# A change to a kernel

A Trainium2 kernel in raw Bass. Each change is traced through the code before it is run; then its result is given, and at the end why.

## The inputs

The reference program's inputs, by name, type and shape:

~~~text
x: float32 [1250, 1024]
src: int32 [20000]
dst: int32 [20000]
edge_type_8: int32 [20000]
L0_gnn_rms_w: float32 [1024]
L0_gnn_W_down: float32 [1024, 256]
L0_gnn_Wl: float32 [256, 256]
L0_gnn_Wr: float32 [256, 256]
L0_gnn_att: float32 [4, 64]
L0_gnn_W_up: float32 [256, 1024]
L1_gnn_W: float32 [1024, 1024]
L1_gnn_a: float32 [1, 2048]
L2_gnn_weight: float32 [8, 1024, 1024]
L2_gnn_root: float32 [1024, 1024]
L2_gnn_bias: float32 [1024]
L2_gnn_w_gate: float32 [2048, 1024]
L2_gnn_b_gate: float32 [1024]
L3_gnn_W: float32 [1024, 1024]
L3_gnn_b: float32 [1024]
~~~

## The kernel

This version passes the check below. Parts that the changes do not touch are left out, as marked.

~~~python
import concourse.bass as bass
from concourse import mybir
from contextlib import ExitStack
F32 = mybir.dt.float32
F32R = mybir.dt.float32r
F16 = mybir.dt.float16
I32 = mybir.dt.int32
ALU = mybir.AluOpType
ACT = mybir.ActivationFunctionType
AX = mybir.AxisListType
P = 128
N = 1250
D = 1024
E = 20000
NT = -(-N // P)
NP = NT * P
TAIL = N - (NT - 1) * P
KD = D // P
HALF = 512
R = 8
HID, H, DH = 256, 4, 64
HK = HID // P
EP = 125
EC = E // EP
G = 4
U = 4
# ... lines 27 to 32 stand in the diff
LN_EPS = 1e-5
class Phase(ExitStack):
    def __init__(self, nc):
        super().__init__()
        self.nc, self.sems = nc, []
        self.callback(self.clear)
    def sem(self, name):
        self.sems.append(self.nc.alloc_semaphore(name))
        return self.sems[-1]
    def clear(self):
        self.nc.clear_and_free_semaphores(self.sems)
        self.nc.all_engine_barrier()
class Count:
    def __init__(self, sem):
        self.sem, self.n = sem, 0
    def up(self, instruction, by=1):
# ... lines 49 to 51 left out
class LayerNormRelu:
    def __init__(self, ctx, nc, tag, ps, src_tiles=None):
        def sem(name):
            return ctx.sem(f"{tag}_{name}")
        def sb(name, shape, dt):
            return ctx.enter_context(nc.sbuf_tensor(f"{tag}_{name}", shape, dt))
        self.nc, self.ps = nc, ps
# ... lines 59 to 76 left out
    def part_hi(self, act, b):
        for half in range(2):
# ... lines 79 to 81 left out
            self.nc.scalar.activation(self.hi[:, b % 2, 4 * half:4 * half + 4, :].rearrange("p k n -> p (k n)"),
                                      self.ps[2 * (b % 2) + half][:, :], ACT.Copy).then_inc(self.hi_ready, 1)
# ... lines 84 to 104 left out
class Norm:
# ... lines 106 to 117 left out
    def vector(self, dve):
# ... lines 119 to 122 left out
        self.nc.vector.scalar_tensor_tensor(out=self.shift[:, :], in0=self.mv[:, :, 0], scalar=-1.0, in1=self.rstd[:, :],
                                            op0=ALU.mult, op1=ALU.mult).then_inc(self.s_ready, 1)
# ... lines 125 to 128 left out
def act_h(nc, act, ln, X, s, b):
    if b >= 2:
        act.wait_ge(ln.turned, 2 * (b - 2) + 2)
    nc.scalar.activation(ln.h[:, b % 2, :], X[:, b, :], ACT.Relu, bias=s.shift[:, b:b + 1],
                         scale=s.rstd[:, b:b + 1]).then_inc(ln.h_ready, 1)
class Weights:
    def __init__(self, ctx, nc, tag, dram, width=D):
        def sem(name):
            return ctx.sem(f"{tag}_{name}")
# ... lines 138 to 149 left out
    def part_hi(self, act, k):
        act.wait_ge(self.loaded[k % 2], 16 * (k // 2 + 1))
        self.nc.scalar.activation(self.hi[:, k, :], self.stage[:, k % 2, :], ACT.Copy).then_inc(self.hi_out, 1)
# ... lines 153 to 156 left out
def row_broadcast(dram_row, width):
    return dram_row.rearrange("(a n) -> a n", a=1).to_broadcast([P, width])
def edge_phase(nc, a, t, cst, X, ps, keep, st):
    with Phase(nc) as ctx:
        def sb(name, shape, dt=F32):
            return ctx.enter_context(nc.sbuf_tensor("e_" + name, shape, dt))
        def sem(name):
            return ctx.sem("e_" + name)
        ident, tri, ones_w = cst["ident"], cst["tri"], cst["weigh"]
        ln = LayerNormRelu(ctx, nc, "n0", ps)
        st.begin(ctx, "s0")
        wd = Weights(ctx, nc, "wd", a["L0_gnn_W_down"], HID)
# ... lines 169 to 182 stand in the diff
        slot_i, slot = sb("slot_i", [P, G], I32), sb("slot", [P, G])
        live = sb("live", [P, 1])
        key = [sb(f"key{q}", [P, EC + G]) for q in range(2)]
# ... lines 186 to 188 left out
        krow = [sb(f"krow{q}", [P, CE]) for q in range(2)]
        eq = [sb(f"eq{q}", [P, G, CE], F16) for q in range(2)]
        eqd = [sb(f"eqd{q}", [P, G, P], F16) for q in range(2)]
        mult = [sb(f"mult{q}", [P, G]) for q in range(2)]
        lead = [sb(f"lead{q}", [P, G]) for q in range(2)]
        row_f = [sb(f"row_f{q}", [P, G]) for q in range(2)]
# ... lines 195 to 203 stand in the diff
        s_w, s_edges, s_rms = sem("w_in"), sem("edges_in"), sem("rms_in")
        s_xtail = sem("x_tail_zero")
        s_zero, s_cleared = sem("zero_ready"), [sem("pairs_cleared"), sem("typed_cleared")]
        s_rms_done = sem("wd_scaled")
        s_ss, s_ms, s_rr, s_rrms = sem("sumsq"), sem("meansq"), sem("rroot"), sem("rrms")
        s_xd, s_xdT, s_xdhi, s_xdlo, s_xlmm, s_xl = (sem(n) for n in (
            "xd_ready", "xd_turned", "xd_hi", "xd_lo", "lr_done", "xlr_ready"))
        s_wl_hi, s_wl_lo = sem("wlr_hi_out"), sem("wlr_lo_out")
# ... lines 212 to 217 stand in the diff
        s_put, s_self_put = sem("pairs_put"), sem("self_loops_put")
        s_free, s_landed, s_begun = sem("gathered_read"), sem("puts_landed"), sem("gather_begun")
# ... lines 220 to 235 stand in the diff
            for b in range(NT):
                rows = P if b < NT - 1 else TAIL
                if b == NT - 1:
                    sp.wait_ge(s_xtail, 1)
                sp.dma_start(X[0:rows, b, :], a["x"][b * P:b * P + rows, :]).then_inc(s_x[b], 16)
            with nc.allow_non_contiguous_dma(reason="1024 scales, one per partition and tile"):
                sp.dma_start(rms[:, :], a["L0_gnn_rms_w"].rearrange("(k p) -> p k", p=P)).then_inc(s_rms, 16)
            for j, w in enumerate(("L0_gnn_Wl", "L0_gnn_Wr")):
# ... lines 244 to 260 stand in the diff
            nc.gpsimd.iota(slot_i[:, :], pattern=[[P, G]], base=0, channel_multiplier=1).then_inc(s_iota, 1)
            pool.wait_ge(s_tab[0], 16 * NT)
            pool.wait_ge(s_tab[1], 16 * NT)
            def gather(i, u):
                n = U * i + u
                pool.wait_ge(s_idx, n + 1)
                pool.wait_ge(s_free, n + 1)
                nc.gpsimd.sem_inc(s_begun, 1)
                for j in range(G):
                    pool.indirect_dma_start(out=gl[u % U][:, j, :], out_offset=None, in_=xl_dram[:, :],
                                            in_offset=bass.IndirectOffsetOnAxis(ap=idx_s[u % U][:, j:j + 1], axis=0)).then_inc(s_gl[u % U], 16)
                    pool.indirect_dma_start(out=gr[u % U][:, j, :], out_offset=None, in_=xr_dram[:, :],
                                            in_offset=bass.IndirectOffsetOnAxis(ap=idx_d[u % U][:, j:j + 1], axis=0)).then_inc(s_gr[u % U], 16)
            def put(i, u, first=False):
                n = U * i + u
                pool.wait_ge(s_pay, n + 1)
                if not first:
                    pool.wait_ge(s_put, n * 16 * G)
                nc.gpsimd.sem_inc(s_landed, 1)
                for j in range(G):
                    pool.indirect_dma_start(out=pairs[:, :], out_offset=bass.IndirectOffsetOnAxis(ap=pair_idx[u % 2][:, j:j + 1], axis=0),
                                            in_=pay[u % 2][:, j, :], in_offset=None, compute_op=ALU.add).then_inc(s_put, 16)
            for u in range(U - 1):
                gather(0, u)
            pool.wait_ge(s_self_put, 16 * NT)
            nc.gpsimd.sem_inc(s_landed, 1)
            gather(0, U - 1)
            put(0, 0, first=True)
            with pool.Fori(0, CH // U - 1) as i:
                for u in range(U):
                    gather(i, u + U)
                    put(i, u + 1)
# ... lines 293 to 299 stand in the diff
                act.wait_ge(s_xtail, 2)
                act.dma_start(tile[0:EP, 0:EC], a[name].rearrange("(p c) -> p c", c=EC)).then_inc(s_edges, 16)
            act.wait_ge(s_rms, 16)
# ... lines 303 to 312 stand in the diff
                if b < NT:
                    act_h(nc, act, ln, X, st, b)
                    act.wait_ge(ln.h_ready, b + 1)
# ... lines 316 to 319 left out
                if 0 <= b - 2 < NT:
# ... lines 321 to 325 left out
                    nc.scalar.activation(xd[:, c % 2, :], ps[(4, 7)[c % 2]][:, 0:HID], ACT.Copy, scale=rrms[:, c:c + 1]).then_inc(s_xd, 1)
                if 0 <= b - 3 < NT:
                    c = b - 3
                    act.wait_ge(s_xlmm, c + 1)
                    if c >= 2:
# ... lines 331 to 337 stand in the diff
                    if c >= 2:
                        act.wait_ge(s_xlmm, c - 1)
                    nc.scalar.activation(xd_hi[:, c % 2, :, :].rearrange("p k n -> p (k n)"), ps[5][:, 0:HID], ACT.Copy).then_inc(s_xdhi, 1)
            def keys_out(n, q):
                act.wait_ge(s_krow, n + 1)
# ... lines 343 to 351 stand in the diff
            def link(ins):
                chain.up(ins)
                dve.wait_ge(s_chain, chain.n)
            link(nc.vector.memset(X[:, NT - 1, :], 0.0))
            nc.vector.sem_inc(s_xtail, 1)
# ... lines 357 to 359 left out
            nc.vector.sem_inc(s_xtail, 1)
            nc.vector.memset(zero[:, :], 0.0).then_inc(s_zero, 1)
            for b in range(NT):
                dve.wait_ge(s_x[b], 16)
# ... lines 364 to 369 stand in the diff
                nc.vector.tensor_scalar(wd.stage[:, k % 2, :], wd.stage[:, k % 2, :], rms[:, k:k + 1], None, ALU.mult).then_inc(s_rms_done, 1)
                wd.part_lo(dve, k)
            dve.wait_ge(s_wl_hi, 1)
# ... lines 373 to 376 left out
            link(nc.vector.tensor_scalar(node_f[:, :], node_f[:, :], float(NP + 1), None, ALU.mult))
# ... lines 378 to 380 left out
            link(nc.vector.tensor_scalar(spill[0][:, :], slot[:, :], float(NP * NP), None, ALU.add))
            link(nc.vector.tensor_scalar(spill[1][:, :], slot[:, :], float(R * NP * NP), None, ALU.add))
            dve.wait_ge(s_edges, 48)
            link(nc.vector.scalar_tensor_tensor(out=key[0][:, 0:EC], in0=dst[:, 0:EC], scalar=float(NP), in1=src[:, 0:EC], op0=ALU.mult, op1=ALU.add))
            link(nc.vector.scalar_tensor_tensor(out=key[1][:, 0:EC], in0=typ[:, :], scalar=float(NP), in1=src[:, 0:EC], op0=ALU.mult, op1=ALU.add))
            link(nc.vector.scalar_tensor_tensor(out=key[1][:, 0:EC], in0=key[1][:, 0:EC], scalar=float(NP), in1=dst[:, 0:EC], op0=ALU.mult, op1=ALU.add))
            for q in range(2):
                link(nc.vector.memset(key[q][:, EC:EC + G], 0.0))
                sp_all = spill[q][:, :].unsqueeze(1).to_broadcast([P, CH, G])
                k3, r3 = (v[q][:, 0:EC].rearrange("p (c g) -> p c g", g=G) for v in (key, rel))
                link(nc.vector.tensor_tensor(r3, k3, sp_all, ALU.subtract))
                link(nc.vector.tensor_scalar(rel[q][:, :], rel[q][:, :], live[:, 0:1], None, ALU.mult))
                link(nc.vector.tensor_tensor(k3, r3, sp_all, ALU.add))
                link(nc.vector.tensor_copy(kcol[q][:, :], key[q][:, 0:G]))
# ... lines 395 to 405 stand in the diff
                if b < NT:
                    ln.part_lo(dve, b)
                    dve.wait_ge(s_ss, b + 1)
                    nc.vector.tensor_scalar(meansq[:, b:b + 1], sumsq[:, b:b + 1], 1.0 / D, 1e-6, ALU.mult, ALU.add).then_inc(s_ms, 1)
                    dve.wait_ge(s_rr, b + 1)
                    nc.vector.reciprocal(rrms[:, b:b + 1], rroot[:, b:b + 1]).then_inc(s_rrms, 1)
                if 0 <= b - 2 < NT:
                    c = b - 2
                    dve.wait_ge(s_xdhi, c + 1)
                    nc.vector.tensor_tensor(xd_lo[:, c % 2, :, :].rearrange("p k n -> p (k n)"), ps[5][:, 0:HID],
# ... lines 416 to 418 left out
            for u in range(U - 1):
                nc.vector.tensor_copy(idx_s[u][:, :], src[:, u * G:(u + 1) * G])
                link(nc.vector.tensor_copy(idx_d[u][:, :], dst[:, u * G:(u + 1) * G]))
                nc.vector.sem_inc(s_idx, 1)
            before = chain.n
            nc.vector.sem_inc(s_eq, 2)
            nc.vector.sem_inc(s_free, U)
            def chunk(i, u, at):
                steps = [0]
                def step(ins):
                    ins.then_inc(s_chain, 1)
                    steps[0] += 1
                    dve.wait_ge(s_chain, at + steps[0])
                n = U * i + u
                cols = bass.ds(n * G, G)
                after = bass.ds(n * G + G, G)
                ahead = bass.ds(n * G + (U - 1) * G, G)
# ... lines 436 to 441 stand in the diff
                    for g in range(G):
                        ins = nc.vector.tensor_scalar(eq[q][:, g, :], krow[q][:, :], key[q][:, bass.ds(n * G + g, 1)], None, ALU.is_equal)
                    step(ins)
                    diagonal = eq[q][:, :, :].rearrange("p g (c e) -> p (g c) e", e=P)[:, 0:G * G:G + 1, :]
                    nc.vector.tensor_tensor(eqd[q][:, :, :], diagonal, tri[:, :].unsqueeze(1).to_broadcast([P, G, P]), ALU.mult).then_inc(s_eq, 1)
# ... lines 447 to 472 stand in the diff
                    assert got == per, got
        @block.tensor
        def _(pe):
            pe.wait_ge(wd.lo_out, KD)
            pe.wait_ge(s_wl_lo, 1)
            for b in range(NT + 3):
                if b < NT:
                    ln.turn(pe, ident[:, :], b)
                if 0 <= b - 1 < NT:
# ... lines 482 to 484 left out
                    ln.product(pe, c, wd.hi, wd.lo, [ps[(4, 7)[c % 2]][:, 0:HID]], HID)
# ... lines 486 to 493 left out
                if 0 <= b - 3 < NT:
                    c = b - 3
                    pe.wait_ge(s_xdlo, c + 1)
                    if c >= 1:
                        pe.wait_ge(s_xl, c)
# ... lines 499 to 503 left out
            nc.tensor.sem_inc(s_mult, 2)
            with pe.Fori(0, CH) as i:
                pe.wait_ge(s_keys, i + 1)
                for q in range(2):
                    pe.wait_ge(s_krow_out, 2 * i + 2)
                    for g in range(G):
                        last = nc.tensor.transpose(ps[q][:, g * P:(g + 1) * P],
                                                   kcol[q][:, g:g + 1].to_broadcast([P, P]), ident[:, :])
# ... lines 512 to 520 left out
def pair_phase(nc, a, t, cst, X, ps, keep, st):
    with Phase(nc) as ctx:
        def sb(name, shape, dt=F32):
            return ctx.enter_context(nc.sbuf_tensor("p_" + name, shape, dt))
        def sem(name):
            return ctx.sem("p_" + name)
# ... lines 527 to 550 left out
        keep_xl, mult8, idx8 = keep["xl"], keep["mult8"], keep["idx8"]
# ... lines 552 to 554 left out
        def _(sp):
            sp.dma_start(wu[:, :, :], a["L0_gnn_W_up"].rearrange("(k p) n -> p k n", p=P)).then_inc(s_w, 16)
            for b in range(NT):
                if b >= 2:
                    sp.wait_ge(s_row_free, b - 1)
                sp.dma_start(row[b % 2][:, :, :], rows_dram[b * P * NP:(b + 1) * P * NP, :].rearrange("(p n) w -> p n w", p=P)).then_inc(s_row[b % 2], 16)
# ... lines 561 to 568 left out
        def _(pool):
            for n in range(NT * H):
# ... lines 571 to 574 left out
                ins = nc.gpsimd.tensor_tensor(lg[:, n % LG, :].unsqueeze(2), row[b % 2][:, :, 1 + h:2 + h], ninv[b % 2][:, :].unsqueeze(2), ALU.mult)
                ins.then_inc(s_lg, 1)
                if h == H - 1:
                    pool.wait_ge(s_lg, n + 1)
                    nc.gpsimd.sem_inc(s_row_free, 1)
        @block.vector
        def _(dve):
            chain = Count(s_chain)
            def link(ins):
                chain.up(ins)
                dve.wait_ge(s_chain, chain.n)
# ... lines 586 to 592 left out
            def finish(b):
                dve.wait_ge(s_head, H * (b + 1))
# ... lines 595 to 597 left out
                nc.vector.tensor_tensor(agg[:, :].rearrange("p (h d) -> p h d", d=DH), sums[:, :, 0:DH],
                                        iden[:, :].unsqueeze(2).to_broadcast([P, H, DH]), ALU.mult).then_inc(s_norm, 1)
# ... lines 600 to 604 left out
            def least_one(b):
# ... lines 606 to 609 left out
                nc.vector.sem_inc(s_least, 1)
            def invert(b):
# ... lines 612 to 614 left out
                nc.vector.scalar_tensor_tensor(out=ninv[u][:, :], in0=least[:, :], scalar=-2.0, in1=ninv[u][:, :],
                                               op0=ALU.add, op1=ALU.mult).then_inc(s_inv, 1)
            def mask(n):
# ... lines 618 to 621 left out
                nc.vector.tensor_scalar(neg[:, b, h:h + 1], top[:, b, h:h + 1], -1.0, None, ALU.mult).then_inc(s_neg, 1)
            def weigh(n):
# ... lines 624 to 626 left out
                nc.vector.tensor_tensor(pc[:, n % 2, :], lg[:, n % LG, :], cnt[n // H % 2][:, :], ALU.mult).then_inc(s_pc, 1)
# ... lines 628 to 646 left out
        def _(act):
            act.wait_ge(s_w, 16)
            nc.scalar.activation(wu_hi[:, :, :], wu[:, :, :], ACT.Copy).then_inc(s_whi, 1)
            def evac(n):
                for c, (k0, kn) in enumerate(CUTS):
# ... lines 652 to 654 left out
                    nc.scalar.activation(pT[:, n % 2, k0:k0 + kn, :].rearrange("p k n -> p (k n)"), ps[(3 * n + c) % 4][:, 0:kn * P], ACT.Copy).then_inc(s_pT, 1)
            def agg_hi_out(b):
# ... lines 657 to 659 left out
                nc.scalar.activation(agg_hi[:, :, :].rearrange("p k n -> p (k n)"), ps[5][:, 0:HID], ACT.Copy).then_inc(s_ahi, 1)
            def count(b):
                u = b % 2
                act.wait_ge(s_row[u], 16 * (b // 2 + 1))
                if b >= 2:
                    act.wait_ge(s_cntout[u], 16 * (b // 2))
                    act.wait_ge(s_pc, H * (b - 1))
                nc.scalar.activation(cnt[u][:, :].unsqueeze(2), row[u][:, :, 0:1], ACT.Copy).then_inc(s_cnt, 1)
            def guess(b):
                u = b % 2
                act.wait_ge(s_least, b + 1)
                if b >= 2:
                    act.wait_ge(s_lg, H * (b - 1))
                nc.scalar.activation(ninv[u][:, :], least[:, :], ACT.Ln).then_inc(s_lnout, 1)
                act.wait_ge(s_lnout, b + 1)
                nc.scalar.activation(ninv[u][:, :], ninv[u][:, :], ACT.Exp, scale=-1.0).then_inc(s_guess, 1)
# ... lines 676 to 735 left out
def product_phase(nc, a, t, cst, X, ps, st, tag, weight, finish, new_norm=True):
    with Phase(nc) as ctx:
# ... lines 738 to 741 left out
        done = ctx.sem(tag + "_read")
# ... lines 743 to 784 left out
        def _(pe):
            ln.turn(pe, cst["ident"][:, :], 0)
            for b in range(NT):
                if b + 1 < NT:
                    ln.turn(pe, cst["ident"][:, :], b + 1)
                if b >= 2:
                    pe.wait_ge(done, b - 1)
# ... lines 792 to 794 left out
        self.nc, self.ln, self.done, self.ps, self.X = nc, ln, done, ps, X
# ... lines 796 to 812 left out
def attention_phase(nc, a, t, cst, X, ps, st, h1, al, ar):
    a_row = a["L1_gnn_a"].rearrange("a n -> (a n)")
    class F(Finish):
        def make(self, ctx):
            def sem(name):
                return ctx.sem("a_" + name)
# ... lines 819 to 823 left out
        def scalar(self, act, b):
# ... lines 825 to 827 left out
            last.then_inc(self.done, 1)
        def vector(self, dve, b):
            if b == 0:
                dve.wait_ge(self.vec_in, 16)
            dve.wait_ge(self.done, b + 1)
            for j, out in enumerate((al, ar)):
                if 2 * b + j > 0:
                    dve.wait_ge(self.chain, 2 * b + j)
                nc.vector.tensor_tensor_reduce(out=self.prod[:, :], in0=h1[:, b, :], in1=self.vec[:, j * D:(j + 1) * D], scale=1.0, scalar=0.0,
                                               op0=ALU.mult, op1=ALU.add, accum_out=out[:, b:b + 1]).then_inc(self.chain, 1)
# ... lines 838 to 840 left out
def neighbour_phase(nc, a, t, cst, X, ps, st, h1, al, ar, dinv, keep):
    with Phase(nc) as ctx:
        def sb(name, shape, dt=F32):
            return ctx.enter_context(nc.sbuf_tensor("q_" + name, shape, dt))
        def sem(name):
            return ctx.sem("q_" + name)
# ... lines 847 to 858 left out
        s_agg, s_neg, s_en, s_x, s_out = sem("agg_done"), sem("neg_ready"), sem("exp_ready"), sem("x_ready"), sem("x_out")
# ... lines 860 to 862 left out
        def _(sp):
            for k in range(NT):
                sp.dma_start(p[:, k, :], t["counts"][k * P:(k + 1) * P, :]).then_inc(s_p[k // 5], 16)
            for b in range(NT):
                sp.wait_ge(s_x, b + 1)
# ... lines 868 to 870 left out
        def _(pool):
            for c in range(CH):
                if c >= 1:
                    pool.wait_ge(s_typed, 16 * G * c)
                for j in range(G):
                    e = c * G + j
                    pool.indirect_dma_start(out=t["typed"][:, :], out_offset=bass.IndirectOffsetOnAxis(ap=keep["idx8"][:, e:e + 1], axis=0),
                                            in_=keep["mult8"][:, e:e + 1], in_offset=None, compute_op=ALU.add).then_inc(s_typed, 16)
            pool.wait_ge(s_typed, 16 * G * CH)
        @block.scalar
        def _(act):
            for c in range(3):
                n = min(4, NT - 4 * c)
                act.wait_ge(s_row, c + 1)
                nc.scalar.activation(al_row[:, 4 * c * P:(4 * c + n) * P], ps[c][:, 0:n * P], ACT.Copy).then_inc(s_rowout, 1)
            act.wait_ge(s_deg, 1)
            nc.scalar.activation(root[:, :], ps[3][:, 0:NT], ACT.Sqrt).then_inc(s_root, 1)
            for k in range(NT):
# ... lines 889 to 891 left out
                nc.scalar.activation(ex[:, k % 2, :], u2[:, k % 2, :], ACT.Exp, scale=-1.0).then_inc(s_ex, 1)
            for b in range(NT):
                act.wait_ge(s_neg, b + 1)
                if b >= 2:
                    act.wait_ge(s_x, b - 1)
                nc.scalar.activation(en[:, b % 2, :], neg[:, b % 2, :], ACT.Exp).then_inc(s_en, 1)
        @block.vector
        def _(dve):
            chain = Count(s_chain)
            def link(ins):
                chain.up(ins)
                dve.wait_ge(s_chain, chain.n)
# ... lines 904 to 906 left out
            for k in range(NT):
# ... lines 908 to 911 left out
                nc.vector.scalar_tensor_tensor(out=u2[:, k % 2, :], in0=u1[:, k % 2, :], scalar=0.1, in1=u1[:, k % 2, :], op0=ALU.mult, op1=ALU.max).then_inc(s_u, 1)
                if k >= 1:
                    dve.wait_ge(s_ex, k)
                    nc.vector.tensor_tensor(p[:, k - 1, :], p[:, k - 1, :], ex[:, (k - 1) % 2, :], ALU.mult).then_inc(s_pr, 1)
            dve.wait_ge(s_ex, NT)
            nc.vector.tensor_tensor(p[:, NT - 1, :], p[:, NT - 1, :], ex[:, (NT - 1) % 2, :], ALU.mult).then_inc(s_pr, 1)
# ... lines 918 to 929 left out
            def end(b):
# ... lines 931 to 933 left out
                nc.vector.scalar_tensor_tensor(out=X[:, b, :], in0=en[:, b % 2, :], scalar=-1.0, in1=X[:, b, :], op0=ALU.add, op1=ALU.add).then_inc(s_x, 1)
                dve.wait_ge(s_x, b + 1)
# ... lines 936 to 965 left out
def gate_x_phase(nc, a, t, cst, X, ps, st, h16):
    class F(Finish):
        def make(self, ctx):
            def sem(name):
                return ctx.sem("g_" + name)
# ... lines 971 to 974 left out
        def sync(self, sp):
            sp.dma_start(self.bias[:, :], row_broadcast(a["L2_gnn_b_gate"], D)).then_inc(self.bias_in, 16)
            for b in range(NT + 1):
# ... lines 978 to 980 left out
                if b >= 1:
                    sp.wait_ge(self.done, b)
# ... lines 983 to 996 left out
        def vector(self, dve, b):
# ... lines 998 to 1004 left out
            last.then_inc(self.done, 1)
    product_phase(nc, a, t, cst, X, ps, st, "g2", a["L2_gnn_w_gate"][D:2 * D, :], lambda ctx, ln, done: F(nc, ctx, ln, done, ps, X))
def root_phase(nc, a, t, cst, X, ps, st):
    class F(Finish):
# ... lines 1009 to 1013 left out
        def vector(self, dve, b):
# ... lines 1015 to 1019 left out
            last.then_inc(self.done, 1)
        def vector_end(self, dve):
            dve.wait_ge(self.done, NT)
    product_phase(nc, a, t, cst, X, ps, st, "o2", a["L2_gnn_root"], lambda ctx, ln, done: F(nc, ctx, ln, done, ps, X), new_norm=False)
def relation_phase(nc, a, t, cst, X, ps, h16):
    with Phase(nc) as ctx:
        def sb(name, shape, dt=F32):
            return ctx.enter_context(nc.sbuf_tensor("r_" + name, shape, dt))
        def sem(name):
            return ctx.sem("r_" + name)
# ... lines 1030 to 1041 left out
        s_sum, s_shi, s_slo = sem("sums_done"), sem("s_hi_out"), sem("s_lo_out")
# ... lines 1043 to 1050 left out
        def _(pool):
            def load(r, c, n, u, wait=True):
                c0, cw = DCH[c]
                if wait:
                    pool.wait_ge(s_cread, n - 1)
                    nc.gpsimd.sem_inc(s_begun, 1)
# ... lines 1057 to 1076 left out
        def _(act):
            def body(r, first):
                for c in range(NC):
                    c0, cw = DCH[c]
                    for k in range(KD):
                        g = c * KD + k
                        act.wait_ge(s_sum, r * (NC * KD) + (g + 1))
                        if not (first and c == 0) and k == 0:
                            act.wait_ge(s_mm, r * TILES + TILES * 0 + before[c])
                        nc.scalar.activation(s_hi[:, k, 0:cw], ps[g % AB][:, 0:cw], ACT.Copy).then_inc(s_shi, 1)
                        if c == 0:
# ... lines 1088 to 1090 left out
                            nc.scalar.activation(w_hi[:, k, :], stage[:, k % 2, :], ACT.Copy).then_inc(s_whi, 1)
# ... lines 1092 to 1096 left out
        def _(dve):
            def body(r, first):
                for c in range(NC):
# ... lines 1100 to 1114 left out
                    nc.vector.sem_inc(s_inv, 1)
# ... lines 1116 to 1125 left out
            dve.wait_ge(s_add, R * TILES)
        @block.tensor
        def _(pe):
            def sums(r, c, par, first):
# ... lines 1130 to 1132 left out
                for k in range(KD):
# ... lines 1134 to 1140 left out
                    last.then_inc(s_sum, 1)
# ... lines 1142 to 1148 left out
                nc.tensor.sem_inc(s_cread, 1)
            def products(r, c, first):
                c0, cw = DCH[c]
                for i in range(cw // P):
# ... lines 1153 to 1164 left out
                    if b == NT - 1:
                        pe.wait_ge(s_mm, r * TILES + TILES)
                        nc.tensor.sem_inc(s_wfree, KD)
# ... lines 1168 to 1178 left out
def gate_phase(nc, a, t, cst, X, ps, st):
    with Phase(nc) as ctx:
        def sb(name, shape, dt=F32):
            return ctx.enter_context(nc.sbuf_tensor("z_" + name, shape, dt))
        def sem(name):
            return ctx.sem("z_" + name)
# ... lines 1185 to 1189 left out
        s_turn, s_hi, s_lo, s_mm, s_th, s_z, s_x, s_out = (sem(n) for n in (
# ... lines 1191 to 1194 left out
        def _(sp):
            w.load(sp)
            for b in range(NT):
                if b >= 2:
                    sp.wait_ge(s_x, b - 1)
                for n in ins:
                    sp.dma_start(ins[n][:, b % 2, :], t[n][b * P:(b + 1) * P, :]).then_inc(arrived[b % 2], 16)
            for b in range(NT):
                sp.wait_ge(s_x, b + 1)
# ... lines 1204 to 1206 left out
        def _(act):
            for b in range(NT):
# ... lines 1209 to 1211 left out
                for n in range(2):
# ... lines 1213 to 1217 left out
                    nc.scalar.activation(hi[:, b % 2, 4 * n:4 * n + 4, :].rearrange("p k n -> p (k n)"), ps[2 * (b % 2) + n][:, :], ACT.Copy).then_inc(s_hi, 1)
                if b >= 2:
                    act.wait_ge(s_x, b - 1)
                nc.scalar.activation(th[:, b % 2, :], X[:, b, :], ACT.Tanh).then_inc(s_th, 1)
        @block.vector
        def _(dve):
            chain = Count(s_chain)
            def link(ins_):
                chain.up(ins_)
                dve.wait_ge(s_chain, chain.n)
# ... lines 1228 to 1232 left out
            for b in range(NT + 1):
# ... lines 1234 to 1241 left out
                if b >= 1:
# ... lines 1243 to 1252 left out
                    nc.vector.sem_inc(s_z, 1)
# ... lines 1254 to 1257 left out
                    nc.vector.tensor_tensor(X[:, c, :], x2, th[:, u, :], ALU.add).then_inc(s_x, 1)
                    dve.wait_ge(s_x, b)
# ... lines 1260 to 1284 left out
def linear_phase(nc, a, t, cst, X, ps, st, dinv):
    with Phase(nc) as ctx:
        def sb(name, shape, dt=F32):
            return ctx.enter_context(nc.sbuf_tensor("l_" + name, shape, dt))
        def sem(name):
            return ctx.sem("l_" + name)
# ... lines 1291 to 1306 left out
        def _(act):
            st.scalar(act)
            for g in range(2 * KD):
                o, n = g // 2, g % 2
                act.wait_ge(s_turn, g + 1)
                nc.scalar.activation(w_hi[:, 4 * n:4 * n + 4, o * P:(o + 1) * P], ps[4 + g % 4][:, :].rearrange("p (k n) -> p k n", n=P), ACT.Copy).then_inc(s_hi, 1)
# ... lines 1313 to 1316 left out
        def _(dve):
# ... lines 1318 to 1324 left out
            for b in range(NT + 1):
                if b < NT:
                    ln.part_lo(dve, b)
                if b >= 1:
# ... lines 1329 to 1335 left out
                    nc.vector.tensor_scalar(X[:, c, :], X[:, c, :], dinv[:, c:c + 1], None, ALU.mult).then_inc(s_chain, 1)
# ... lines 1337 to 1355 left out
def spread_phase(nc, a, t, cst, X, ps, dinv, out):
    with Phase(nc) as ctx:
        def sb(name, shape, dt=F32):
            return ctx.enter_context(nc.sbuf_tensor("f_" + name, shape, dt))
        def sem(name):
            return ctx.sem("f_" + name)
# ... lines 1362 to 1366 left out
        s_x, s_mm, s_add, s_out = [sem("x_in0"), sem("x_in1")], sem("sums_done"), sem("x_added"), sem("out")
# ... lines 1368 to 1373 left out
        def _(act):
            for k in range(NT):
                nc.scalar.activation(y_hi[:, k, :], X[:, k, :], ACT.Copy).then_inc(s_hi, 1)
        @block.sync
        def _(sp):
            for b in range(NT + 1):
                if b < NT:
                    if b >= 2:
                        sp.wait_ge(s_out, 16 * (b - 1))
                    sp.dma_start(x3[:, b % 2, :], t["x3"][b * P:(b + 1) * P, :]).then_inc(s_x[b % 2], 16)
                if b >= 1:
                    q = b - 1
                    rows = P if q < NT - 1 else TAIL
                    sp.wait_ge(s_add, q + 1)
                    sp.dma_start(out[q * P:q * P + rows, :], x3[0:rows, q % 2, :]).then_inc(s_out, 16)
            sp.wait_ge(s_out, 16 * NT)
        @block.vector
        def _(dve):
# ... lines 1392 to 1394 left out
            for b in range(NT):
                dve.wait_ge(s_x[b % 2], 16 * (b // 2 + 1))
                dve.wait_ge(s_mm, b + 1)
                for n in range(2):
                    cut = slice(n * HALF, (n + 1) * HALF)
                    last = nc.vector.scalar_tensor_tensor(out=x3[:, b % 2, cut], in0=ps[2 * (b % 4) + n][:, :], scalar=dinv[:, b:b + 1],
                                                          in1=x3[:, b % 2, cut], op0=ALU.mult, op1=ALU.add)
# ... lines 1402 to 1415 left out
def constants(nc, cst):
    with Phase(nc) as ctx:
# ... lines 1418 to 1430 left out
        def _(dve):
            nc.vector.memset(cst["weigh"][:, 0:1], 1.0)
            nc.vector.memset(cst["weigh"][:, 1:2], 1.0 + LATER)
            nc.vector.memset(cst["weigh"][:, 2:3], LATER)
# ... lines 1435 to 1442 stand in the diff
    for n in ("x2", "x3", "h2", "zx"):
        t[n] = nc.dram_tensor("t_" + n, [NP, D], F32, kind="Internal").ap()
    with Phase(nc) as ctx:
        def sb(name, shape, dt=F32):
            return ctx.enter_context(nc.sbuf_tensor(name, shape, dt))
        ps = [ctx.enter_context(nc.psum_tensor(f"bank{i}", [P, HALF], F32)) for i in range(8)]
        cst = {"ident": sb("ident", [P, P]), "tri": sb("tri", [P, P], F16), "weigh": sb("weigh", [P, 4], F16),
               "ones": sb("ones", [P, 2]), "ones16": sb("ones16", [P, 2], F16)}
        X = sb("x", [P, NT, D])
# ... lines 1452 to 1455 left out
        with ExitStack() as part:
            def keep_sb(name, shape, dt=F32):
                return part.enter_context(nc.sbuf_tensor(name, shape, dt))
            keep["xl"] = keep_sb("keep_xl", [P, NT, H, DH + 2])
# ... lines 1460 to 1475 left out
def kernel(**inputs):
# ... lines 1477 to 1482 left out
    for name in _INS:
        x = _np.ascontiguousarray(inputs[name])
        arrays[f"in_{name}_dram"] = x
        args[name] = nc.dram_tensor(f"in_{name}_dram", x.shape, _mybir.dt.from_np(x.dtype), kind="ExternalInput").ap()
    out = nc.dram_tensor("out_0_dram", (N, D), _mybir.dt.float32, kind="ExternalOutput").ap()
# ... lines 1488 to 1490 left out
~~~

## The check

Each version is built for the chip and then run in the instruction-level simulator with its race detector on. The run must end, and the outputs must be finite and agree with the reference within bounds. A version can fail by a data race, a semaphore race, a deadlock, NaN or inf, wrong values, a read of memory that it has not written, or a refusal by the build. The simulator fills memory that was never written with NaN and refuses most reads of bytes that still belong to an earlier tile.

## Change 1, to the kernel above

~~~diff
--- before.py
+++ after.py
@@ -27,6 +27,8 @@
 CH = EC // G
 CE = G * P
 PAY = 1 + H
+HL = HID + H
+ZW = 3200
 LATER = 1024.0
 FAR = 1.0e30
 DCH = [(0, 512), (512, 512), (1024, 256)]
@@ -169,14 +171,14 @@
         rms = sb("rms", [P, KD])
         wlr = sb("wlr", [P, HK, 2 * HID])
         wlr_hi, wlr_lo = sb("wlr_hi", [P, HK, 2 * HID], F32R), sb("wlr_lo", [P, HK, 2 * HID], F32R)
-        att = sb("att", [P, HID])
-        zero = sb("zero", [P, 6400])
+        att, att2 = sb("att", [P, HID]), sb("att2", [P, HID])
+        zero = sb("zero", [P, ZW])
         sumsq, meansq, rroot, rrms = sb("sumsq", [P, NT]), sb("meansq", [P, NT]), sb("rroot", [P, NT]), sb("rrms", [P, NT])
         sq = sb("sq", [P, D])
         xd = sb("xd", [P, 2, HID])
         xd_hi, xd_lo = sb("xd_hi", [P, 2, HK, P], F32R), sb("xd_lo", [P, 2, HK, P], F32R)
-        xlr = sb("xlr", [P, 2, 2 * HID])
-        sg, sv, sw = sb("sg", [P, HID]), sb("sv", [P, HID]), sb("sw", [P, HID])
+        xlr = sb("xlr", [P, 2, 2 * HL])
+        sg, sv, sw = sb("sg", [P, HID]), sb("sv", [P, HID]), sb("sw", [P, 2, HID])
         self_pay = sb("self_pay", [P, NT, PAY])
         node_i, node_f, self_idx = sb("node_i", [P, NT], I32), sb("node_f", [P, NT]), sb("self_idx", [P, NT], I32)
         src, dst, typ = sb("src", [P, EC + U * G], I32), sb("dst", [P, EC + U * G], I32), sb("typ", [P, EC], I32)
@@ -195,9 +197,10 @@
         pair_idx = [sb(f"pair_idx{u}", [P, G], I32) for u in range(2)]
         idx_s = [sb(f"idx_s{u}", [P, G], I32) for u in range(U)]
         idx_d = [sb(f"idx_d{u}", [P, G], I32) for u in range(U)]
-        gl = [sb(f"gl{u}", [P, G, HID]) for u in range(U)]
-        gr = [sb(f"gr{u}", [P, G, HID]) for u in range(U)]
-        gv = sb("gv", [P, G, HID])
+        gl = [sb(f"gl{u}", [P, G, HL]) for u in range(U)]
+        gr = [sb(f"gr{u}", [P, G, HL]) for u in range(U)]
+        gv = [sb(f"gv{u}", [P, G, HID]) for u in range(2)]
+        gw = sb("gw", [P, G, HID])
         logit = sb("logit", [P, G, H])
         pay = [sb(f"pay{u}", [P, G, PAY]) for u in range(2)]
         s_x = [sem(f"x_in{i}") for i in range(NT)]
@@ -212,6 +215,7 @@
         s_tab, s_xa = [sem("tab0"), sem("tab1")], sem("xl_kept")
         s_chain, s_self, s_iota, s_selfidx = sem("v_chain"), sem("self_pay_ready"), sem("iota"), sem("self_idx_ready")
         s_keys = sem("keys_ready")
+        s_lin, s_sum, s_relu = sem("linear_parts"), sem("edge_sums"), sem("edge_relu")
         s_krow, s_krow_out, s_eq, s_mult = sem("krow_turned"), sem("krow_out"), sem("eq_ready"), sem("mult_done")
         s_idx, s_pay = sem("idx_ready"), sem("pay_ready")
         s_gl, s_gr = [sem(f"gl{u}") for u in range(U)], [sem(f"gr{u}") for u in range(U)]
@@ -220,16 +224,16 @@
         xl_dram, xr_dram, pairs, typed = t["xl"], t["xr"], t["pairs"], t["typed"]
         keep_xl, mult8, idx8 = keep["xl"], keep["mult8"], keep["idx8"]
         n_zero = [(pairs, NP * NP * PAY), (typed, R * NP * NP)]
-        def clear(eng, q, n=6400, pace=None):
+        pieces = [size // (P * ZW) for _, size in n_zero]
+        def clear(eng, q, c):
             tab, size = n_zero[q]
             w = tab.shape[1]
-            flat = tab[0:size // w, :].rearrange("a b -> (a b)").rearrange("(c p n) -> c p n", p=P, n=n)
-            for c in range(flat.shape[0]):
-                if pace:
-                    pace(c)
-                eng.dma_start(flat[c], zero[:, 0:n]).then_inc(s_cleared[q], 16)
-            eng.dma_start(tab[size // w:size // w + CE, :].rearrange("(p n) w -> p (n w)", p=P),
-                          zero[:, 0:CE * w // P]).then_inc(s_cleared[q], 16)
+            if c < pieces[q]:
+                flat = tab[0:size // w, :].rearrange("a b -> (a b)").rearrange("(c p n) -> c p n", p=P, n=ZW)
+                eng.dma_start(flat[c], zero[:, :]).then_inc(s_cleared[q], 16)
+            else:
+                eng.dma_start(tab[size // w:size // w + CE, :].rearrange("(p n) w -> p (n w)", p=P),
+                              zero[:, 0:CE * w // P]).then_inc(s_cleared[q], 16)
         block = ctx.enter_context(nc.Block())
         @block.sync
         def _(sp):
@@ -244,17 +248,25 @@
                 sp.dma_start(wlr[:, :, j * HID:(j + 1) * HID], a[w].rearrange("(k p) n -> p k n", p=P)).then_inc(s_w, 16)
             sp.dma_start(att[:, :], row_broadcast(a["L0_gnn_att"].rearrange("h d -> (h d)"), HID)).then_inc(s_w, 16)
             wd.load(sp)
-            for b in range(NT):
-                sp.wait_ge(s_xl, b + 1)
-                sp.dma_start(xl_dram[b * P:(b + 1) * P, :], xlr[:, b % 2, 0:HID]).then_inc(s_tab[b % 2], 16)
-                sp.dma_start(xr_dram[b * P:(b + 1) * P, :], xlr[:, b % 2, HID:2 * HID]).then_inc(s_tab[b % 2], 16)
-            sp.wait_ge(s_cleared[0], 16 * (NP * NP * PAY // (P * 6400) + 1))
+            sp.wait_ge(s_zero, 1)
+            for c in range(pieces[0] + 1):
+                if c >= 2:
+                    sp.wait_ge(s_cleared[0], 16 * (c - 1))
+                clear(sp, 0, c)
+                b = c - 8
+                if 0 <= b < NT:
+                    sp.wait_ge(s_lin, b + 1)
+                    sp.dma_start(xl_dram[b * P:(b + 1) * P, :], xlr[:, b % 2, 0:HL]).then_inc(s_tab[b % 2], 16)
+                    sp.dma_start(xr_dram[b * P:(b + 1) * P, :], xlr[:, b % 2, HL:2 * HL]).then_inc(s_tab[b % 2], 16)
+            sp.wait_ge(s_cleared[0], 16 * (pieces[0] + 1))
             sp.wait_ge(s_self, NT)
             with nc.allow_non_contiguous_dma(reason="one row of the table per node"):
                 for b in range(NT):
                     rows = pairs[b * P * (NP + 1):(b * P + P - 1) * (NP + 1) + 1:NP + 1, :]
                     sp.dma_start(rows, self_pay[:, b, :]).then_inc(s_self_put, 16)
-            clear(sp, 1, 3200, lambda c: sp.wait_ge(s_pay, c + 1))
+            for c in range(pieces[1] + 1):
+                sp.wait_ge(s_pay, c + 1)
+                clear(sp, 1, c)
         @block.gpsimd
         def _(pool):
             nc.gpsimd.iota(node_i[:, :], pattern=[[P, NT]], base=0, channel_multiplier=1).then_inc(s_iota, 1)
@@ -293,7 +305,7 @@
             for u in range(1, U):
                 put(CH // U - 1, u)
             pool.wait_ge(s_put, CH * G * 16)
-            pool.wait_ge(s_cleared[1], 16 * (R * NP * NP // (P * 3200) + 1))
+            pool.wait_ge(s_cleared[1], 16 * (pieces[1] + 1))
         @block.scalar
         def _(act):
             for name, tile in (("src", src), ("dst", dst), ("edge_type_8", typ)):
@@ -303,10 +315,7 @@
             for k in range(KD):
                 act.wait_ge(s_rms_done, k + 1)
                 nc.scalar.activation(wd.hi[:, k, :], wd.stage[:, k % 2, :], ACT.Copy).then_inc(wd.hi_out, 1)
-            act.wait_ge(s_x[NT - 1], 16)
             act.wait_ge(s_w, 48)
-            act.wait_ge(s_zero, 1)
-            clear(act, 0)
             nc.scalar.activation(wlr_hi[:, :, :], wlr[:, :, :], ACT.Copy).then_inc(s_wl_hi, 1)
             st.scalar(act)
             for b in range(NT + 3):
@@ -331,7 +340,8 @@
                         act.wait_ge(s_tab[c % 2], 32 * (c // 2))
                         act.wait_ge(s_self, c - 1)
                         act.wait_ge(s_xa, c - 1)
-                    nc.scalar.activation(xlr[:, c % 2, :], ps[6][:, :], ACT.Copy).then_inc(s_xl, 1)
+                    nc.scalar.activation(xlr[:, c % 2, :].rearrange("p (t n) -> p t n", t=2)[:, :, 0:HID],
+                                         ps[6][:, :].rearrange("p (t n) -> p t n", t=2), ACT.Copy).then_inc(s_xl, 1)
                 if 0 <= b - 2 < NT:
                     c = b - 2
                     act.wait_ge(s_xdT, c + 1)
@@ -343,9 +353,13 @@
                 act.wait_ge(s_eq, n + 1)
                 nc.scalar.activation(krow[q][:, :], ps[q][:, :], ACT.Copy).then_inc(s_krow_out, 1)
             nc.scalar.sem_inc(s_krow_out, 2)
-            with act.Fori(0, CH) as i:
-                keys_out(2 * i, 0)
-                keys_out(2 * i + 1, 1)
+            with act.Fori(0, CH // U) as i:
+                for u in range(U):
+                    n = U * i + u
+                    keys_out(2 * n, 0)
+                    keys_out(2 * n + 1, 1)
+                    act.wait_ge(s_sum, n + 1)
+                    nc.scalar.activation(gv[u % 2][:, :, :], gl[u][:, :, 0:HID], ACT.Relu, scale=0.8).then_inc(s_relu, 1)
         @block.vector
         def _(dve):
             chain = Count(s_chain)
@@ -364,6 +378,7 @@
                 st.tile(X, b, link)
             dve.wait_ge(s_w, 48)
             link(nc.vector.tensor_scalar(att[:, :], att[:, :], -1.0, None, ALU.mult))
+            link(nc.vector.tensor_scalar(att2[:, :], att[:, :], 0.2, None, ALU.mult))
             dve.wait_ge(s_rms, 16)
             for k in range(KD):
                 dve.wait_ge(wd.loaded[k % 2], 16 * (k // 2 + 1))
@@ -395,11 +410,18 @@
             nc.vector.sem_inc(s_keys, 1)
             def self_loops(c):
                 dve.wait_ge(s_xl, c + 1)
-                nc.vector.tensor_copy(keep_xl[:, c, :, 0:DH], xlr[:, c % 2, 0:HID].rearrange("p (h d) -> p h d", d=DH)).then_inc(s_xa, 1)
-                link(nc.vector.tensor_tensor(sg[:, :], xlr[:, c % 2, 0:HID], xlr[:, c % 2, HID:2 * HID], ALU.add))
+                both = xlr[:, c % 2, :].rearrange("p (t n) -> p t n", t=2)
+                xl_, xr_ = xlr[:, c % 2, 0:HID], xlr[:, c % 2, HL:HL + HID]
+                if c >= 1:
+                    dve.wait_ge(s_self, c)
+                link(nc.vector.tensor_tensor(sw[:, :, :], both[:, :, 0:HID], att2[:, :].unsqueeze(1).to_broadcast([P, 2, HID]), ALU.mult))
+                nc.vector.tensor_reduce(both[:, :, HID:HL], sw[:, :, :].rearrange("p t (h d) -> p t h d", d=DH), axis=AX.X, op=ALU.add).then_inc(s_lin, 1)
+                nc.vector.tensor_copy(keep_xl[:, c, :, 0:DH], xl_.rearrange("p (h d) -> p h d", d=DH)).then_inc(s_xa, 1)
+                link(nc.vector.tensor_tensor(sg[:, :], xl_, xr_, ALU.add))
                 link(nc.vector.scalar_tensor_tensor(out=sv[:, :], in0=sg[:, :], scalar=0.2, in1=sg[:, :], op0=ALU.mult, op1=ALU.max))
-                link(nc.vector.tensor_tensor(sw[:, :], sv[:, :], att[:, :], ALU.mult))
-                nc.vector.tensor_reduce(self_pay[:, c, 1:PAY], sw[:, :].rearrange("p (h d) -> p h d", d=DH), axis=AX.X, op=ALU.add).then_inc(s_self, 1)
+                dve.wait_ge(s_lin, c + 1)
+                link(nc.vector.tensor_tensor(sw[:, 0, :], sv[:, :], att[:, :], ALU.mult))
+                nc.vector.tensor_reduce(self_pay[:, c, 1:PAY], sw[:, 0, :].rearrange("p (h d) -> p h d", d=DH), axis=AX.X, op=ALU.add).then_inc(s_self, 1)
             link(nc.vector.memset(keep_xl[:, :, :, DH:DH + 2], 1.0))
             link(nc.vector.memset(self_pay[:, :, 0:1], 1.0))
             for b in range(NT + 3):
@@ -436,6 +458,9 @@
                 nc.vector.tensor_copy(idx_s[(u + U - 1) % U][:, :], src[:, ahead])
                 step(nc.vector.tensor_copy(idx_d[(u + U - 1) % U][:, :], dst[:, ahead]))
                 nc.vector.sem_inc(s_idx, 1)
+                dve.wait_ge(s_gl[u], (i + 1) * 16 * G)
+                dve.wait_ge(s_gr[u], (i + 1) * 16 * G)
+                nc.vector.tensor_tensor(gl[u][:, :, :], gl[u][:, :, :], gr[u][:, :, :], ALU.add).then_inc(s_sum, 1)
                 for q in range(2):
                     dve.wait_ge(s_krow_out, 2 * n + q + 3)
                     dve.wait_ge(s_mult, 2 * n + q + 1)
@@ -447,26 +472,26 @@
                 nc.vector.tensor_copy(kcol[0][:, :], key[0][:, after])
                 step(nc.vector.tensor_copy(kcol[1][:, :], key[1][:, after]))
                 nc.vector.sem_inc(s_keys, 1)
-                dve.wait_ge(s_gl[u], (i + 1) * 16 * G)
-                dve.wait_ge(s_gr[u], (i + 1) * 16 * G)
-                step(nc.vector.tensor_tensor(gl[u][:, :, :], gl[u][:, :, :], gr[u][:, :, :], ALU.add))
-                step(nc.vector.scalar_tensor_tensor(out=gv[:, :, :], in0=gl[u][:, :, :], scalar=0.2, in1=gl[u][:, :, :], op0=ALU.mult, op1=ALU.max))
-                nc.vector.sem_inc(s_free, 1)
-                step(nc.vector.tensor_tensor(gv[:, :, :], gv[:, :, :], att[:, :].unsqueeze(1).to_broadcast([P, G, HID]), ALU.mult))
-                step(nc.vector.tensor_reduce(logit[:, :, :].rearrange("p g h -> p (g h)"), gv[:, :, :].rearrange("p g (h d) -> p (g h) d", d=DH), axis=AX.X, op=ALU.add))
                 dve.wait_ge(s_landed, n + 1)
-                for q in range(2):
+                def rows(q):
                     dve.wait_ge(s_mult, 2 * n + q + 3)
                     m = mult[q][:, :] if q == 0 else mult8[:, cols]
                     step(nc.vector.tensor_copy(m, ps[2 + q][:, 0:G]))
                     step(nc.vector.tensor_scalar(lead[q][:, :], m, LATER, None, ALU.is_lt))
                     step(nc.vector.tensor_tensor(row_f[q][:, :], lead[q][:, :], rel[q][:, cols], ALU.mult))
                     step(nc.vector.tensor_tensor(pair_idx[u % 2][:, :] if q == 0 else idx8[:, cols], row_f[q][:, :], spill[q][:, :], ALU.add))
+                rows(0)
+                dve.wait_ge(s_relu, n + 1)
+                step(nc.vector.tensor_tensor(gw[:, :, :], gv[u % 2][:, :, :], att[:, :].unsqueeze(1).to_broadcast([P, G, HID]), ALU.mult))
+                step(nc.vector.tensor_reduce(logit[:, :, :].rearrange("p g h -> p (g h)"), gw[:, :, :].rearrange("p g (h d) -> p (g h) d", d=DH), axis=AX.X, op=ALU.add))
+                step(nc.vector.tensor_tensor(logit[:, :, :], logit[:, :, :], gl[u][:, :, HID:HL], ALU.add))
+                nc.vector.sem_inc(s_free, 1)
+                rows(1)
                 step(nc.vector.tensor_tensor(pay[u % 2][:, :, 1:PAY], logit[:, :, :], mult[0][:, :].unsqueeze(2).to_broadcast([P, G, H]), ALU.mult))
                 step(nc.vector.tensor_copy(pay[u % 2][:, :, 0:1], mult[0][:, :].unsqueeze(2)))
                 nc.vector.sem_inc(s_pay, 1)
                 return steps[0]
-            per = 18
+            per = 17
             with dve.Fori(0, CH // U) as i:
                 for u in range(U):
                     got = chunk(i, u, i * (U * per) + (before + u * per))
@@ -1435,8 +1460,8 @@
             nc.vector.memset(cst["ones"][:, :], 1.0)
             nc.vector.memset(cst["ones16"][:, :], 1.0)
 def gnn_kernel(nc, a, out, stop=None):
-    t = {"xl": nc.dram_tensor("t_xl", [NP, HID], F32, kind="Internal").ap(),
-         "xr": nc.dram_tensor("t_xr", [NP, HID], F32, kind="Internal").ap(),
+    t = {"xl": nc.dram_tensor("t_xl", [NP, HL], F32, kind="Internal").ap(),
+         "xr": nc.dram_tensor("t_xr", [NP, HL], F32, kind="Internal").ap(),
          "pairs": nc.dram_tensor("t_pairs", [NP * NP + CE, PAY], F32, kind="Internal").ap(),
          "typed": nc.dram_tensor("t_typed", [R * NP * NP + CE, 1], F32, kind="Internal").ap(),
          "counts": nc.dram_tensor("t_counts", [NP, NP], F32, kind="Internal").ap()}
~~~

### Trace

1. Inventory in diff order.
 - New constants: HL = 260, ZW = 3200.
 - New or reshaped SBUF: att2, zero [P,3200], xlr [P,2,520], sw [P,2,256], gl and gr 260 wide, gv doubled, gw.
 - New semaphores: s_lin, s_sum, s_relu.
 - `clear` now issues one piece, with `pieces`.
 - SP clears pairs (s_zero, s_cleared[0]), interleaves the table stores (s_lin, s_tab), then clears typed on s_pay.
 - The pool's final s_cleared[1] count is rewritten.
 - ACT loses its clear and the waits on s_x[NT-1] and s_zero. It copies ps[6] into two parts of xlr.
 - ACT's key loop is unrolled by U and gains a Relu into gv.
 - DVE builds att2, self_loops makes linear parts, chunk is reordered, and per = 17.
 - DRAM t_xl and t_xr become 260 wide.

2. Piece sizes. pairs holds 1280·1280·5 = 8192000 elements and 128·3200 = 409600, so pieces[0] = 20 exactly. typed holds 13107200, so pieces[1] = 32 exactly. The spill piece of pairs reads 512·5/128 = 20 columns of zero, and that of typed reads 4. The pool waits for 16·33, which is what c = 0..32 gives. For typed, `sp.wait_ge(s_pay, c + 1)` reaches 33 of 40.

3. Is every table row stored? b = c - 8 runs 0..9 for c = 8..17, inside 0..20. Each s_tab parity gets five tiles times 32 = 160 = 16·NT, the pool's wait. ACT at c = 2 waits for s_tab[0] ≥ 32, exactly tile 0's two stores. Tile 2 cannot be stored yet, because its s_lin depends on this ACT copy. Those counts are all-or-nothing.

4. xlr contents. ACT writes columns 0:256 and 260:516 from ps[6] viewed as [P,2,256]. The DVE reduction writes 256:260 and 516:520. SP waits `s_lin, b + 1`, incremented by that reduction, and DVE had already waited on s_xl, so both writers precede the stores. ACT's overwrite waits on s_tab, s_self and s_xa. Every column gathered later is written.

5. Can sw be overwritten too soon? For c ≥ 1, `dve.wait_ge(s_self, c)` covers the last reduction of tile c-1. Before `sw[:, 0, :]` is rewritten, `s_lin, c + 1` covers the first reduction. att2 is built by a link. The Trainium skill (VectorE: DVE Perf Modes) warns that the DRAIN does not make a same-engine read-after-write safe. The dependent operations here are all linked or waited. This closes.

6. Pacing of the pairs clears.
~~~python
if c >= 2:
    sp.wait_ge(s_cleared[0], 16 * (c - 1))
clear(sp, 0, c)
~~~
 At c = 0 and 1 two DMAs are issued, each adding 16, with 32 in flight. At c = 2 the wait is for 16. At c = 10 pieces 0..9 have been issued, total 160, and the wait is for 144. At c = 20 it is 304 of 320. Does one set of increments meet each wait? At c = 2, piece 0 alone can supply 16, and so can eight from piece 0 with eight from piece 1. The Trainium skill (DMA: Bandwidth & Descriptors) says engines finish independently, completion is not FIFO per issuing engine, and two DMAs in flight sharing one semaphore can fill each other's count. Nothing between the two issues orders them. This wait can be met by different increments.

7. Does this harm data? The source zero is read-only and the pieces are disjoint. Before the self rows SP waits for 16·21 = 336, the full total. So bytes are safe, while the intermediate wait remains ambiguous on s_cleared[0]. By contrast, the printed DMA waits elsewhere use either parity semaphores or the total issued: s_x has one per tile, s_edges waits 48, s_put waits n·64 after n puts. The removed clear had no wait on s_cleared between its pieces.

8. Start-up deadlock? DVE memsets zero and increments s_zero before its tile waits, and SP has queued all x loads first. ACT's removed waits guarded its own clear. Its `wlr_hi` still has s_w ≥ 48. The table stores need only s_lin and the DMA completions. No cycle appears.

9. Edge loop at n = 0. DVE waits for the gathers, adds gl and gr, and raises s_sum to 1 before it needs s_krow_out ≥ 3. ACT runs both keys_out (s_eq starts at 2), then Relu on s_sum ≥ 1. DVE takes s_relu ≥ 1 after rows(0). At n = 5, keys_out(10) needs s_eq ≥ 11 and chunk 4 has left 12. PE needs s_keys ≥ 6, also given by chunk 4. At n = 39 (i = 9, u = 3), s_sum and s_relu reach 40. This makes progress.

10. Buffer reuse. Relu n writes gv[u%2], last read by chunk n-2's linked multiply, and s_sum n+1 follows it. s_free is raised after the logit addition's step. By then s_relu proves ACT's read and, through s_sum, the reads of gr. Gather 4 waits for s_free ≥ 5, chunk 0's increment on top of 4. The idx slot rewritten in chunk n belonged to gather n-1, whose landing chunk n-1 awaited. Chunk n waits for s_landed ≥ n+1; for n ≥ 1 the last of those increments comes from put n-1, before gather n+4 on the pool, so no cycle forms.

11. Step count: 1 index, 2 comparisons, 1 kcol, 4 in rows(0), 3 for the logits, 4 in rows(1), 2 for pay. The sum is 17, equal to per. The arithmetic holds: 0.2·x + 0.8·relu(x) is the leaky form, with the sign carried by att and att2.

12. Space: zero shrinks by 12800 bytes. att2 and sw add 2048, gv and gw 8192, xlr 64, gl and gr 512, total 10816. The net is a decrease. The Relu and the split copy use SBUF or PSUM operands that ScalarE may access.

13. Weighing. Values, progress, space and buffer reuse all close. What remains is step 6, a wait for 16·(c-1) with 16·c already issued on one semaphore, present in the program on every schedule. The likely first failure is a semaphore race on s_cleared[0]. A pass would need the detector to treat completions on SP's queue as ordered. In that case the riskiest new access is the Relu's read of gl, closed by `act.wait_ge(s_sum, n + 1)`.

Verdict before the run: it fails with a semaphore race (chance of passing: 30 in 100).

### Result

The version failed with a semaphore race.

~~~text
SemaphoreRace: SP (I-129) waits for semaphore $129 e_pairs_cleared >= 16, which can be met by SP (I-126) (incremented it to 16) and also by SP (I-127) (incremented it to 32): on hardware the wait may pass after either.
~~~

## Trying a fix

Step 6 found this fault: pieces 0 and 1 (I-126, I-127) both add 16 to `e_pairs_cleared` before I-129 waits for 16, so either can supply it. A repair needs one semaphore per in-flight slot, which keeps the two-deep pacing.

~~~diff
--- before.py
+++ after.py
@@ -207,5 +207,5 @@
         s_w, s_edges, s_rms = sem("w_in"), sem("edges_in"), sem("rms_in")
         s_xtail = sem("x_tail_zero")
-        s_zero, s_cleared = sem("zero_ready"), [sem("pairs_cleared"), sem("typed_cleared")]
+        s_zero, s_cleared = sem("zero_ready"), [[sem("pairs_cleared0"), sem("pairs_cleared1")], [sem("typed_cleared")]]
         s_rms_done = sem("wd_scaled")
         s_ss, s_ms, s_rr, s_rrms = sem("sumsq"), sem("meansq"), sem("rroot"), sem("rrms")
@@ -228,11 +228,12 @@
         def clear(eng, q, c):
             tab, size = n_zero[q]
+            done = s_cleared[q][c % len(s_cleared[q])]
             w = tab.shape[1]
             if c < pieces[q]:
                 flat = tab[0:size // w, :].rearrange("a b -> (a b)").rearrange("(c p n) -> c p n", p=P, n=ZW)
-                eng.dma_start(flat[c], zero[:, :]).then_inc(s_cleared[q], 16)
+                eng.dma_start(flat[c], zero[:, :]).then_inc(done, 16)
             else:
                 eng.dma_start(tab[size // w:size // w + CE, :].rearrange("(p n) w -> p (n w)", p=P),
-                              zero[:, 0:CE * w // P]).then_inc(s_cleared[q], 16)
+                              zero[:, 0:CE * w // P]).then_inc(done, 16)
         block = ctx.enter_context(nc.Block())
         @block.sync
@@ -252,5 +253,5 @@
             for c in range(pieces[0] + 1):
                 if c >= 2:
-                    sp.wait_ge(s_cleared[0], 16 * (c - 1))
+                    sp.wait_ge(s_cleared[0][c % 2], 16 * (c // 2))
                 clear(sp, 0, c)
                 b = c - 8
@@ -259,5 +260,6 @@
                     sp.dma_start(xl_dram[b * P:(b + 1) * P, :], xlr[:, b % 2, 0:HL]).then_inc(s_tab[b % 2], 16)
                     sp.dma_start(xr_dram[b * P:(b + 1) * P, :], xlr[:, b % 2, HL:2 * HL]).then_inc(s_tab[b % 2], 16)
-            sp.wait_ge(s_cleared[0], 16 * (pieces[0] + 1))
+            for k in range(2):
+                sp.wait_ge(s_cleared[0][k], 16 * ((pieces[0] + 2 - k) // 2))
             sp.wait_ge(s_self, NT)
             with nc.allow_non_contiguous_dma(reason="one row of the table per node"):
@@ -306,5 +308,5 @@
                 put(CH // U - 1, u)
             pool.wait_ge(s_put, CH * G * 16)
-            pool.wait_ge(s_cleared[1], 16 * (pieces[1] + 1))
+            pool.wait_ge(s_cleared[1][0], 16 * (pieces[1] + 1))
         @block.scalar
         def _(act):
~~~

Before piece c its parity semaphore has exactly c // 2 clears issued, and the wait asks for all of them, so no other increment can meet it. The final waits ask for 11 and 10 clears, 21 in all. Typed keeps one semaphore with a single wait for its full 33. The cost is one more semaphore. The remaining risk is a second fault in the reordered edge loop, hidden by this early stop, or a left-out line that uses `s_cleared`; neither looks likely. Chance of passing: 82 in 100.

The patched version passed the check.

The pass bears out the cause and shows no second fault; the patched version was not run on a chip. The patch cures the fault: each pacing wait now asks for the whole count issued on its semaphore. It costs one more semaphore and gives up no part of the change. "A repair needs one semaphore per in-flight slot" is too strong: waiting for `16 * c` on one semaphore would also close it, without the two-deep overlap.

## Why change 1 failed

A wait for at least a count that is a sum of whole increments is sound when any increment that it does not count is ordered after the wait or after the increments that it counts. Step 6 cites the DMA page for why clears in flight together lack that order. Before the change nothing waited between the pieces of `pairs`, and the one printed wait on their semaphore asked for the full total.

By the code, an early pass would not damage data on a chip: the final wait still precedes the self rows, so only the pacing loosens.

The trace in hindsight. Step 6 decided it, and step 7 rightly separated the harmless bytes from the ambiguous wait. Recounted: pieces 20 and 32, final wait 336, 17 steps per chunk, and 10816 bytes added against 12800 freed. The patched version keeps the `s_lin`, `s_sum` and `s_relu` scheme, the split `xlr` and `per = 17`, so its pass settles the doubts of steps 3 to 5 and 8 to 12 for the check, though not for a chip. The typed clears still share one semaphore there, but it is waited on only at its full total, 16·33.

To carry over. When a change paces a stream of DMAs with waits on their completion semaphore, compare each threshold with everything that may have been issued on that semaphore by then. A threshold below that total, as with a window of two on one semaphore, can be met by different DMAs even when no data is at risk, unless each increment that it does not count is ordered after the wait or after those that it counts.
